# A change to a kernel

A Trainium2 kernel in raw Bass. Each change is traced through the code before it is run; then its result is given, and at the end why.

## The inputs

From the reference program:

~~~python
kernel_name = 'mk_adaln_d1_jaxref_r4_b2f533'
~~~

The reference program's inputs, by name, type and shape:

~~~text
L0_attn_x: float32 [8, 512, 256]
L0_attn_Wq: float32 [256, 256]
L0_attn_bq: float32 [256]
L0_attn_Wk: float32 [256, 256]
L0_attn_bk: float32 [256]
L0_attn_Wv: float32 [256, 256]
L0_attn_bv: float32 [256]
L0_attn_Wo: float32 [256, 256]
L0_attn_bo: float32 [256]
L0_attn_token_positions: int32 [512]
L0_ffn_switch_w: float32 [256, 8]
L0_ffn_switch_b: float32 [8]
L0_ffn_w1: float32 [8, 256, 1024]
L0_ffn_b1: float32 [8, 1024]
L0_ffn_w2: float32 [8, 1024, 256]
L0_ffn_b2: float32 [8, 256]
L0_c: float32 [8, 256]
L0_wmod: float32 [256, 1536]
~~~

## The kernel

This version passes the check below. Parts that the changes do not touch are left out, as marked.

~~~python
import concourse.bass as bass
from concourse import mybir
from contextlib import ExitStack, nullcontext
from math import prod
F32 = mybir.dt.float32
F16 = mybir.dt.float16
BF16 = mybir.dt.bfloat16
I32 = mybir.dt.int32
ALU = mybir.AluOpType
ACT = mybir.ActivationFunctionType
AX = mybir.AxisListType
B, S, D = 8, 512, 256
H = 16
DK = D // H
P = 128
QT = S // P
NT = B * QT
KC = D // P
# ... lines 19 to 21 left out
HG = 4
G = H // HG
NU = B * G
HW = 64
# ... lines 26 to 30 left out
LEAD = 5
# ... lines 32 to 36 left out
LAG = 7
# ... lines 38 to 52 left out
EXP_UPTO = [1 + max(i for i, s in enumerate(EXP_SHOTS) if s[0] == kb) for kb in range(QT)]
P_AT = [HG * sum(S - P * k for k in range(kb)) for kb in range(QT + 1)]
def ge(eng, sem, count):
    if isinstance(count, int) and count <= 0:
        return
    eng.wait_ge(sem, count)
def build(nc, x, wq, bq, wk, bk, wv, bv, wo, bo, switch_w, switch_b, w1, b1, w2, b2, c, wmod,
          rope_cos, rope_sin, out):
    with ExitStack() as whole:
        sems = {}
        def sem(name):
            if name not in sems:
# ... lines 65 to 71 stand in the diff
        ident = sb("ident", [P, P])
        sw_b = sb("sw_b", [P, E])
        w_dram = nc.dram_tensor("w_dram", [E, P, 2, 2 * KC * F], F16, kind="Internal").ap()
        attention_part(nc, sem, x, wq, bq, wk, bk, wv, bv, wo, bo, c, wmod, rope_cos, rope_sin, switch_w, switch_b,
                       w1, w2, row_dram, mods_dram, w_dram, logits, ident, sw_b)
        routed_part(nc, sem, ident, sw_b, logits, b1, b2, row_dram, w_dram, out)
def attention_part(nc, sem, x, wq, bq, wk, bk, wv, bv, wo, bo, c, wmod, rope_cos, rope_sin, switch_w, switch_b,
                   w1, w2, row_dram, mods_dram, w_dram, logits, ident, sw_b):
    with ExitStack() as ctx:
        def sb(name, shape, dt=F32):
            return ctx.enter_context(nc.sbuf_tensor(name, shape, dt))
        def bank(name):
            return ctx.enter_context(nc.psum_tensor(name, [P, 512], F32))
        def bank_pair(name):
            return ctx.enter_context(nc.psum_tensor(name, [P, 2, 512], F32))
        xs = sb("xs", [P, 2, QT, D])
# ... lines 88 to 94 stand in the diff
        row_eps = sb("row_eps", [P, 2])
        row_rstd = sb("row_rstd", [P, 2])
        h_tr = sb("h_tr", [P, QT, KC, P])
# ... lines 98 to 104 left out
        h_t = sb("h_t", [P, KC, P])
# ... lines 106 to 113 left out
        prob = sb("prob", [P, 2, P_AT[QT]])
# ... lines 115 to 118 left out
        att_t = sb("att_t", [P, QT, KC, P])
        raw = sb("raw", [P, 2, PIECE])
        halves = sb("halves", [P, 2, 2 * PIECE], F16)
        gated = sb("gated", [P, D])
        w_qkv = sb("w_qkv", [P, KC, 3 * D])
# ... lines 124 to 130 stand in the diff
        ps_a, ps_b = bank("ps_a"), bank("ps_b")
        ps_max, ps_sc = bank_pair("ps_max"), bank_pair("ps_sc")
        ps_pv, ps_nd = bank("ps_pv"), bank("ps_nd")
        nat = prob[:, 0, 0:3 * KC * D].rearrange("p (w c i) -> p w c i", w=3, c=KC)
        nat_o = prob[:, 1, 0:KC * D].rearrange("p (c i) -> p c i", c=KC)
        wmod_sb = prob[:, 0, 1536:1536 + KC * 6 * D].rearrange("p (c n) -> p c n", c=KC)
        c_sb = prob[0:B, 1, 512:512 + D]
# ... lines 138 to 147 stand in the diff
        rows_v = row_dram[:, 0:2 * D].rearrange("(b t p) d -> b p t d", t=QT, p=P)
        def piece_raw(m):
            e, c = m // 8, m % 8
# ... lines 151 to 162 left out
            return both[:, :, 0, :], both[:, :, 1, :], both, stored[:, 2 * (c - 4):2 * (c - 3), :, :]
        raw_loaded, w_scaled, w_hi, w_lo, w_stored = ([sem(f"{n}{m}") for m in range(2)] for n in
# ... lines 165 to 170 stand in the diff
        row_stats, row_mv_done, row_var, row_rs = sem("row_stats"), sem("row_mv_done"), sem("row_var"), sem("row_rs")
        hat_done, scaled_done, h_done = sem("hat_done"), sem("scaled_done"), sem("h_done")
        htr_ps, htr_kept = sem("htr_ps"), sem("htr_kept")
        logit_ps, logit_t_kept, logit_tp, logits_kept = (sem("logit_ps"), sem("logit_t_kept"), sem("logit_tp"),
                                                         sem("logits_kept"))
        w_loaded, wo_loaded, mod_loaded, c_loaded = sem("w_loaded"), sem("wo_loaded"), sem("mod_loaded"), sem("c_loaded")
        bias_loaded, rope_loaded = sem("bias_loaded"), sem("rope_loaded")
        bias_spread = sem("bias_spread")
        idents_done, consts_done = sem("idents_done"), sem("consts_done")
        wt_ps, wt_kept, c_exp_done, silu_done = sem("wt_ps"), sem("wt_kept"), sem("c_exp_done"), sem("silu_done")
        ct_ps, ct_kept, mod_ps, mod_kept = sem("ct_ps"), sem("ct_kept"), sem("mod_ps"), sem("mod_kept")
        gates_ps, gates_done, gates_saved = sem("gates_ps"), sem("gates_done"), sem("gates_saved")
# ... lines 183 to 198 left out
        o_ps, gated_done, x1_done = sem("o_ps"), sem("gated_done"), sem("x1_done")
        block = ctx.enter_context(nc.Block())
        def place(n):
            return (n // QT) % 2, n % QT
        def lead_banks(T):
            return (ps_b[:, :], ps_a[:, :]) if T % 2 == (LEAD - 1) % 2 else (ps_sc[:, 1, :], ps_sc[:, 0, :])
        tail_banks = (ps_a, ps_b, ps_sc[:, 0, :], ps_sc[:, 1, :])
        @block.sync
# ... lines 207 to 214 stand in the diff
            sp.dma_start(wmod_sb[:, :, 0:2 * D], wmod_v[:, :, 0:2 * D]).then_inc(mod_loaded, 16)
            sp.dma_start(cos_t[:, :, :], rope_cos.rearrange("(t p) d -> p t d", p=P)).then_inc(rope_loaded, 16)
# ... lines 217 to 222 stand in the diff
            sp.wait_ge(bias_split, 3)
            for n in range(3):
                sp.dma_start(bias3[n:n + 1, :].rearrange("a (r e) -> a r e", e=64), bias_parts[:, n, :]).then_inc(bias_spread, 16)
            sp.dma_start(xs[:, 1, :, :], x_v[1]).then_inc(xs_loaded[1], 16)
# ... lines 227 to 233 stand in the diff
            def store_rows(b):
                sp.wait_ge(x1_done, QT * (b + 1))
                sp.wait_ge(h_done, QT * (b + 1))
                sp.dma_start(rows_v[b], rows[:, b % 2, :, :]).then_inc(rows_stored[b % 2], 16)
            def load_xr(b):
                sp.wait_ge(rows_stored[b % 2], 16 * (b // 2))
                sp.dma_start(rows[:, b % 2, :, D:2 * D], x_v[b]).then_inc(xr_loaded[b % 2], 16)
            def spread_gate(b):
                sp.dma_start(row_dram[b * S:(b + 1) * S, AT_GATE:AT_GATE + D],
                             mods_dram[0, b, :].partition_broadcast(S)).then_inc(gate_rows_saved, 16)
            def load_piece(m):
                ge(sp, w_lo[m % 2], m // 2)
# ... lines 246 to 256 left out
            sp.wait_ge(gates_done, 1)
            sp.dma_start(mods_dram.rearrange("g b d -> b g d"), mod_r).then_inc(gates_saved, 16)
# ... lines 259 to 261 left out
            for U in range(NU):
                for m in (2 * U, 2 * U + 1):
                    if m + 2 < 2 * NU:
                        load_piece(m + 2)
                    store_piece(m)
                if U % 4 == 1 and U // 4 + 3 < B:
# ... lines 268 to 275 left out
            for b in range(NU // 4 - 2, B):
                store_rows(b)
            for half in range(2):
                sp.wait_ge(rows_stored[half], 16 * (B // 2))
                sp.wait_ge(w_stored[half], 16 * NU)
            sp.wait_ge(gate_rows_saved, 16 * B)
        @block.gpsimd
        def _(pool):
# ... lines 284 to 290 left out
            nc.gpsimd.memset(ones3[:, :], 1.0).then_inc(consts_done, 1)
# ... lines 292 to 303 left out
            def rotate(T):
                par, t = place(T)
                pool.wait_ge(rope_done, 3 * T + 3)
                ge(pool, hi_done, 2 * T)
                ge(pool, lo_done, 2 * T)
                nc.gpsimd.tensor_tensor(rot[:, :], rot_a[:, :], rot_b[:, :], ALU.add).then_inc(rot_done, 1)
                q_v = q_aug[:, par, t, :].rearrange("p (h w) -> p h w", w=HW)
                nc.gpsimd.memset(q_v[:, :, 3 * DK:3 * DK + 1], 0.0).then_inc(row_cleared, 1)
            def clear_future(U, kb):
                pool.wait_ge(exp_done, NSHOT * U + EXP_UPTO[kb])
                diag = prob[:, U % 2, P_AT[kb]:P_AT[kb + 1]].rearrange("p (h q) -> p h q", h=HG)[:, :, 0:P]
# ... lines 315 to 320 left out
            def row_hat(Y):
                par, t = place(Y)
                at = Y % 2
                if t == 0:
                    ge(pool, rows_stored[par], 16 * (Y // (2 * QT)))
                pool.wait_ge(row_rs, Y + 1)
                nc.gpsimd.tensor_scalar(rows[:, par, t, 0:D], rows[:, par, t, D:2 * D], row_mv[:, at, 0:1], row_rstd[:, at:at + 1],
                                        ALU.subtract, ALU.mult).then_inc(hat_done, 1)
            def row_modulate(Y):
                par, t = place(Y)
                if t == 0:
                    pool.wait_ge(mods_loaded[par], 16 * (Y // (2 * QT) + 1))
                h = rows[:, par, t, 0:D]
                pool.wait_ge(hat_done, Y + 1)
# ... lines 335 to 340 stand in the diff
                nc.gpsimd.tensor_tensor(lo, piece_raw(m)[0], hi, ALU.subtract).then_inc(w_lo[m % 2], 1)
            rstd_of(0)
# ... lines 343 to 363 left out
            for T in range(LEAD):
                rotate(T)
                if T + 2 <= LEAD:
# ... lines 367 to 372 stand in the diff
                if T + 1 < NT:
                    rstd_of(T + 1)
                clear_future(U, 1)
# ... lines 376 to 381 stand in the diff
                    row_hat(U - QT - 1)
                    row_modulate(U - QT - 1)
# ... lines 384 to 393 left out
        def _(pe):
            mm = nc.tensor.matmul
            pe.wait_ge(idents_done, 4)
            for _ in range(WARM):
                mm(ps_nd[:, 0:P], ident16[:, :], ident16[:, :], start=True, stop=True)
# ... lines 399 to 404 left out
            def modulation(first_part, ps):
                for n in range(2 * KC):
                    at = first_part * D + n * P
                    for k in range(KC):
# ... lines 409 to 414 stand in the diff
                              start=(n == 0 and k == 0), stop=(k == KC - 1), skip_group_check=True)
                return last
            pe.wait_ge(silu_done, 1)
            for k in range(KC):
                last = nc.tensor.transpose(ps_b[:, k * B:(k + 1) * B], c_silu[:, k * P:(k + 1) * P], ident[0:B, 0:B])
            last.then_inc(ct_ps, 1)
            pe.wait_ge(w_loaded, 48)
            for n, ps in enumerate((ps_sc[:, 0, :], ps_sc[:, 1, :], ps_max[:, 0, :])):
                weight_transposes(nat[:, n, :, :], ps)
            def x_transposes(T, ps, divided=0):
                pe.wait_ge(xhat_done, T + 1)
                ge(pe, att_done, divided)
# ... lines 427 to 429 left out
            def project_qk(T, k, ps, kept_before):
                if k == 0:
                    pe.wait_ge(ht_done, KC * T + KC)
                    ge(pe, qt_kept, kept_before)
                    mm(ps, ones3[:, :], bias3[:, 0:2 * D], start=True, stop=False)
                last = mm(ps, h_t[:, k, :], w_qkv[:, k, 0:2 * D], start=False, stop=(k == KC - 1))
                if k == KC - 1:
# ... lines 437 to 445 stand in the diff
                pe.wait_ge(hi_done, 2 * T + 2)
                pe.wait_ge(lo_done, 2 * T + 2)
# ... lines 448 to 458 left out
            def max_scores(V, s):
                par, g = place(V)
                qt, first, n = MAX_SHOTS[s]
                L = P * (qt + 1)
                if s == 0 and g == 0:
                    pe.wait_ge(qt_kept, V + QT)
                    pe.wait_ge(kt_kept, V + QT)
                ge(pe, max_done, NSHOT * V + s)
                for m in range(n):
                    pair = 2 * g + first + m
                    for j in range(2):
                        rows = slice(HW * j, HW * (j + 1))
                        mm(ps_max[:, j, m * L:(m + 1) * L], q_t[rows, par, pair, qt * P:(qt + 1) * P],
                           k_t[rows, par, pair, 0:L], start=(m == 0), stop=False, skip_group_check=True)
                for side in range(2):
                    for j in range(2):
                        rows = slice(HW * j, HW * (j + 1))
                        at = L - P + HW * side
                        o = ps_max[:, j, 0:n * L].rearrange("p (m l) -> p m l", m=n)[:, :, at:at + HW]
                        last = mm(o, tri_w[rows, side, :], tri[rows, 0:n, :], start=False, stop=(side == 1),
                                  skip_group_check=True)
                last.then_inc(max_ps, 1)
            def shift_rows(V):
                par, g = place(V)
                pe.wait_ge(negmax_done, V + 1)
                ge(pe, exp_done, NSHOT * V)
# ... lines 485 to 490 left out
            def scores(U, s):
                par, g = place(U)
# ... lines 493 to 498 left out
                for m in range(n):
                    pair = 2 * g + first + m
                    for j in range(2):
                        rows = slice(HW * j, HW * (j + 1))
                        last = mm(ps_sc[:, j, m * L:(m + 1) * L], k_t[rows, par, pair, kb * P:(kb + 1) * P],
                                  q_t[rows, par, pair, kb * P:S], start=(m == 0), stop=(m == n - 1),
                                  skip_group_check=True)
                last.then_inc(sc_ps, 1)
            def weigh(U, kb):
                par, g = place(U)
                pe.wait_ge(masked, QT * U + kb + 1)
                L = S - P * kb
                p_kb = prob[:, U % 2, P_AT[kb]:P_AT[kb + 1]].rearrange("p (j m q) -> p j m q", j=2, m=2)
                for m in range(2):
                    for j in range(2):
                        col = 2 * m + j
                        last = mm(ps_pv[32 * col:32 * col + 32, kb * P:S], v_sb[:, par, kb, HG * g + col, :],
                                  p_kb[:, j, m, :], start=(kb == 0), stop=(kb == QT - 1), skip_group_check=True)
                if kb == 0:
                    last.then_inc(pv0_ps, 1)
                if kb == QT - 1:
                    last.then_inc(pv_ps, 1)
            def tokens_first(W):
                pe.wait_ge(u_kept, W + 1)
                ge(pe, att_done, W)
                ge(pe, x1_done, W - QT + 1)
                for qt in range(QT):
                    last = nc.tensor.transpose(ps_nd[:, qt * P:(qt + 1) * P], u_sb[:, W % 2, qt * P:(qt + 1) * P], ident[:, :])
                last.then_inc(den_ps, 1)
            def att_transposes(X, ps):
                par, t = place(X)
                for k in range(KC):
                    last = nc.tensor.transpose(ps[:, k * P:(k + 1) * P], att[:, par, t, k * P:(k + 1) * P], ident[:, :])
                last.then_inc(att_tp, 1)
# ... lines 533 to 541 stand in the diff
                pe.wait_ge(h_done, Z + 1)
                for k in range(KC):
                    last = nc.tensor.transpose(ps[:, k * P:(k + 1) * P], rows[:, par, t, k * P:(k + 1) * P], ident[:, :])
                last.then_inc(htr_ps, 1)
            def logit_products(b, ps):
                pe.wait_ge(htr_kept, QT * (b + 1))
                for k in range(KC):
                    for t in range(QT):
                        last = mm(ps[32 * t:32 * t + 32, 2 * P:3 * P], sw[:, k, :], h_tr[:, t, k, :],
                                  start=(k == 0), stop=(k == KC - 1), skip_group_check=True)
                last.then_inc(logit_ps, 1)
            def logit_transposes(b, ps):
                pe.wait_ge(logit_t_kept, b + 1)
                nc.tensor.transpose(ps[:, 3 * P:4 * P], logit_t[:, :], ident[:, :]).then_inc(logit_tp, 1)
# ... lines 556 to 558 left out
            modulation(0, ps_nd)
# ... lines 560 to 562 left out
            pe.wait_ge(wt_kept, 3)
            for T in range(LEAD):
# ... lines 565 to 567 left out
                project_v(T, ps_v, T - 1)
                if T + 1 < LEAD:
                    x_transposes(T + 1, ps_pv)
# ... lines 571 to 576 stand in the diff
                    k_transposes(T - 1, ps_v)
            q_transposes(LEAD - 1, ps_b[:, :])
# ... lines 579 to 584 stand in the diff
                    pe.wait_ge(mod_rest_loaded, 16)
                    raw_part(ps_pv, 0, 4)
                if s == 1:
                    raw_part(ps_pv, 1, 3).then_inc(mods_ps, 1)
                if s == 2:
                    pe.wait_ge(ht_done, KC * LEAD + KC)
                    raw_part(ps_nd, 0, 5)
                if s == 3:
                    raw_part(ps_nd, 1, 2).then_inc(gates_ps, 1)
            shift_rows(0)
            for U in range(NU):
                T, V, X, Z = U + LEAD, U + 1, U - QT, U - LAG
                for s in range(NSHOT):
                    if V < NU:
# ... lines 599 to 618 stand in the diff
                        if T < NT:
                            project_v(T, ps_a[:, :], T)
                    if s == 3:
                        if U == 0:
                            pe.wait_ge(mods_kept, 1)
                        weigh(U, 0)
                    if s == 4:
                        if X >= 0:
                            pe.wait_ge(att_done, U)
                            ge(pe, x1_done, X)
                            att_transposes(X, ps_nd)
                        weigh(U, 1)
                    if s == 5:
                        if X >= 0:
                            project_out(X, ps_nd)
                        if T < NT:
                            q_transposes(T, ps_b[:, :])
                        if V < NU:
# ... lines 637 to 647 stand in the diff
            h_transposes(NT - LAG, ps_max[:, 1, :])
            pe.wait_ge(exp_done, NSHOT * NU)
            pe.wait_ge(att_done, NU)
            for X in range(NT - QT, NT):
                att_transposes(X, tail_banks[X % QT])
            h_transposes(NT - LAG + 1, ps_max[:, 0, :])
            for X in range(NT - QT, NT):
                project_out(X, tail_banks[X % QT])
            pe.wait_ge(htr_kept, NT - LAG + 1)
            h_transposes(NT - QT - 1, ps_max[:, 1, :])
            logit_products(B - 2, ps_max[:, 1, :])
            logit_transposes(B - 2, ps_max[:, 1, :])
            for X in range(NT - QT, NT):
                pe.wait_ge(htr_kept, X - 1)
                ge(pe, logits_kept, B - 1 if X % 2 else 0)
                h_transposes(X, ps_max[:, X % 2, :])
            logit_products(B - 1, ps_max[:, 0, :])
            logit_transposes(B - 1, ps_max[:, 0, :])
        @block.scalar
        def _(act):
            act.wait_ge(c_loaded, 16)
            nc.scalar.activation(c_exp, c_sb, ACT.Exp, scale=-1.0).then_inc(c_exp_done, 1)
            for n, ps in enumerate((ps_sc[:, 0, :], ps_sc[:, 1, :], ps_max[:, 0, :])):
                act.wait_ge(wt_ps, n + 1)
                nc.scalar.activation(w_qkv[:, :, n * D:(n + 1) * D], ps.rearrange("p (i o) -> p i o", i=KC),
                                     ACT.Copy).then_inc(wt_kept, 1)
            def keep_v(T, ps, after_unit=None):
                par, t = place(T)
# ... lines 676 to 680 left out
            def hi_parts(T):
                par, t = place(T)
# ... lines 683 to 687 left out
                for w, v in ((0, q_v), (1, k_v)):
                    nc.scalar.activation(v, r[:, w, :, None, :].to_broadcast([P, H, 2, DK]), ACT.Copy).then_inc(hi_done, 1)
            def keep_kt(T, ps):
                par, t = place(T)
                act.wait_ge(aug_ps, 2 * T + 2)
                nc.scalar.activation(k_t[:, par, :, t * P:(t + 1) * P],
                                     ps.bitcast(F16).rearrange("p (m q) -> p m q", q=P), ACT.Copy).then_inc(kt_kept, 1)
            def keep_att(X, ps):
                act.wait_ge(att_tp, X + 1)
                nc.scalar.activation(att_t[:, X % QT, :, :].rearrange("p k m -> p (k m)"), ps[:, 0:KC * P], ACT.Copy).then_inc(att_kept, 1)
            def keep_h(Z, ps):
                act.wait_ge(htr_ps, Z + 1)
                nc.scalar.activation(h_tr[:, Z % QT, :, :].rearrange("p k m -> p (k m)"), ps[:, 0:KC * P], ACT.Copy).then_inc(htr_kept, 1)
            def keep_logit_t(b, ps):
                act.wait_ge(logit_ps, b + 1)
                nc.scalar.activation(logit_t[:, :], ps[:, 2 * P:3 * P], ACT.Copy).then_inc(logit_t_kept, 1)
            def keep_logits(b, ps):
                act.wait_ge(logit_tp, b + 1)
                nc.scalar.activation(logits[:, QT * b:QT * (b + 1), :],
                                     ps[:, 3 * P:4 * P].rearrange("p (t e) -> p t e", t=QT)[:, :, 0:E], ACT.Copy).then_inc(logits_kept, 1)
            def keep_shift(V):
                par, g = place(V)
                for m in range(2):
                    act.wait_ge(shift_ps, 2 * V + 1 + m)
                    nc.scalar.activation(q_t[:, par, 2 * g + m, :], ps_sc[:, m, :].bitcast(F16)[:, 0:S], ACT.Copy).then_inc(shift_kept, 1)
            def exps(U, s):
# ... lines 714 to 716 left out
                p_kb = prob[:, U % 2, P_AT[kb]:P_AT[kb + 1]].rearrange("p (j mq) -> p j mq", j=2)
                nc.scalar.activation(p_kb[:, :, first * L:(first + n) * L], ps_sc[:, :, 0:n * L], ACT.Exp,
                                     scale=SCALE).then_inc(exp_done, 1)
            def high_piece(m):
                act.wait_ge(raw_loaded[m % 2], 16 * (m // 2) + 16)
                ge(act, w_stored[m % 2], 16 * (m // 2))
# ... lines 723 to 729 left out
            for T in range(LEAD):
                keep_v(T, lead_banks(T)[1])
                if T == 0:
                    act.wait_ge(wt_ps, 4)
                    nc.scalar.activation(w_o[:, :, :], ps_max[:, 1, :].rearrange("p (i o) -> p i o", i=KC), ACT.Copy).then_inc(wt_kept, 1)
                if T:
                    keep_kt(T - 1, lead_banks(T - 1)[1])
                hi_parts(T)
            keep_kt(LEAD - 1, ps_a[:, :])
            keep_shift(0)
            for U in range(NU):
                T, V, X, Z = U + LEAD, U + 1, U - QT, U - LAG
                if U == 1:
                    act.wait_ge(gates_saved, 16)
# ... lines 744 to 756 stand in the diff
                    if s == 2:
                        high_piece(2 * U)
                    if s == 4 and X >= 0:
                        keep_att(X, ps_nd)
# ... lines 761 to 767 stand in the diff
            for X in range(NT - QT, NT):
                keep_att(X, tail_banks[X % QT])
            keep_h(NT - LAG + 1, ps_max[:, 0, :])
            keep_h(NT - QT - 1, ps_max[:, 1, :])
            keep_logit_t(B - 2, ps_max[:, 1, :])
            keep_logits(B - 2, ps_max[:, 1, :])
            for X in range(NT - QT, NT):
                keep_h(X, ps_max[:, X % 2, :])
            keep_logit_t(B - 1, ps_max[:, 0, :])
            keep_logits(B - 1, ps_max[:, 0, :])
        @block.vector
        def _(dve):
            done = [0]
            def link(ins):
                done[0] += 1
                ins.then_inc(setup_chain, 1)
                dve.wait_ge(setup_chain, done[0])
            one_plus = mod_s[:, 0, :]
            dve.wait_ge(c_exp_done, 1)
# ... lines 787 to 793 stand in the diff
                    dve.wait_ge(bias_split, n + 1)
                    link(nc.vector.tensor_tensor(bias_f[:, :], bias_f[:, :], bias_parts[:, n, :], ALU.subtract))
            def keep_modulation(ps):
                dve.wait_ge(mod_ps, 1)
                nc.vector.tensor_copy(mod_t[:, 0:KC, :], ps[:, 0:KC * B].rearrange("p (n b) -> p n b", b=B)).then_inc(mod_kept, 1)
                nc.vector.tensor_scalar(mod_t[:, KC:2 * KC, :], ps[:, KC * B:2 * KC * B].rearrange("p (n b) -> p n b", b=B),
                                        1.0, None, ALU.add).then_inc(mod_kept, 1)
            def keep_gates():
                dve.wait_ge(gates_ps, 1)
                g = mod_r[:, 0:2, :]
                nc.vector.tensor_copy(g, ps_nd[0:B, :].rearrange("p (g d) -> p g d", g=2)).then_inc(gates_kept, 1)
                dve.wait_ge(gates_kept, 1)
                link(nc.vector.tensor_scalar(mod_s, g, 0.0, 2.0, ALU.is_ge, ALU.mult))
# ... lines 807 to 814 stand in the diff
                nc.vector.tensor_copy(mod_r[:, 3, :], ps_pv[0:B, D:2 * D]).then_inc(mods_kept, 1)
            def statistics(T):
                par, t = place(T)
# ... lines 818 to 823 left out
                nc.vector.tensor_scalar(var_eps[:, :], mean_var[:, 1:2], LN_EPS, None, ALU.add).then_inc(var_done, 1)
            def normalise(T):
                par, t = place(T)
                dve.wait_ge(rstd_done, T + 1)
                nc.vector.tensor_scalar(xhat[:, :], xs[:, par, t, :], mean_var[:, 0:1], rstd[:, :],
                                        ALU.subtract, ALU.mult).then_inc(xhat_done, 1)
            def modulate(T, ps):
                b = T // QT
                dve.wait_ge(xt_ps, T + 1)
                for k in range(KC):
                    nc.vector.tensor_scalar(h_t[:, k, :], ps[:, k * P:(k + 1) * P],
                                            mod_t[:, KC + k, b:b + 1], mod_t[:, k, b:b + 1],
                                            ALU.mult, ALU.add).then_inc(ht_done, 1)
            def rope(T, ps):
# ... lines 838 to 840 left out
                nc.vector.tensor_tensor(rot_a[:, :].rearrange("p (h d) -> p h d", d=DK), qk,
                                        cos_t[:, t, None, :].to_broadcast([P, 2 * H, DK]), ALU.mult).then_inc(rope_done, 1)
# ... lines 843 to 845 left out
                for e in range(2):
                    nc.vector.tensor_tensor(b2[:, :, :, e], qk2[:, :, :, 1 - e],
                                            s2[:, None, :, e].to_broadcast([P, 2 * H, DK // 2]), ALU.mult).then_inc(rope_done, 1)
            def lo_parts(T):
                par, t = place(T)
# ... lines 851 to 856 left out
            def keep_qt(T, ps):
                par, t = place(T)
# ... lines 859 to 861 left out
            def maxima(V, s):
                qt, first, n = MAX_SHOTS[s]
                L = P * (qt + 1)
                dve.wait_ge(max_ps, NSHOT * V + s + 1)
                dst = row_max[:, V % 2, qt, :].rearrange("p (m j) -> p j m", j=2)[:, :, first:first + n]
                nc.vector.tensor_reduce(dst, ps_max[:, :, 0:n * L].rearrange("p j (m l) -> p j m l", m=n),
                                        AX.X, ALU.max).then_inc(max_done, 1)
            def negated(V):
                par, g = place(V)
                dve.wait_ge(max_done, NSHOT * V + NSHOT)
                q_v = q_aug[:, par, :, :].rearrange("p t (h w) -> p t h w", w=HW)
                nc.vector.tensor_scalar(q_v[:, :, HG * g:HG * (g + 1), 3 * DK], row_max[:, V % 2, :, :],
                                        -1.0, None, ALU.mult).then_inc(negmax_done, 1)
            def divide(W):
                par, g = place(W)
                dve.wait_ge(den_ps, W + 1)
                sums = ps_nd[:, :].rearrange("p (t c d) -> p t c d", t=QT, c=HG)
                nc.vector.reciprocal(recip[:, :, :], sums[:, :, :, DK]).then_inc(recip_done, 1)
                dve.wait_ge(recip_done, W + 1)
                nc.vector.tensor_tensor(att[:, par, :, HG * DK * g:HG * DK * (g + 1)].rearrange("p t (c d) -> p t c d", c=HG),
                                        sums[:, :, :, 0:DK], recip[:, :, :, None].to_broadcast([P, QT, HG, DK]),
                                        ALU.mult).then_inc(att_done, 1)
            def residual(X, ps):
                par, t = place(X)
# ... lines 886 to 891 stand in the diff
                x1 = rows[:, par, t, D:2 * D]
                nc.vector.tensor_tensor(x1, x1, gated[:, :], ALU.add).then_inc(x1_done, 1)
            def row_statistics(Y):
                par, t = place(Y)
                at = Y % 2
                dve.wait_ge(x1_done, Y + 1)
                nc.vector.bn_stats(row_bn[:, :], rows[:, par, t, D:2 * D]).then_inc(row_stats, 1)
                dve.wait_ge(row_stats, Y + 1)
                ge(dve, hat_done, Y - 1)
                nc.vector.bn_aggr(row_mv[:, at, :], row_bn[:, :]).then_inc(row_mv_done, 1)
                dve.wait_ge(row_mv_done, Y + 1)
                nc.vector.tensor_scalar(row_eps[:, at:at + 1], row_mv[:, at, 1:2], LN_EPS, None, ALU.add).then_inc(row_var, 1)
            statistics(0)
            dve.wait_ge(ct_ps, 1)
            nc.vector.tensor_copy(c_t, ps_b[:, 0:KC * B].rearrange("p (c b) -> p c b", c=KC)).then_inc(ct_kept, 1)
            normalise(0)
            keep_modulation(ps_nd)
# ... lines 909 to 913 left out
            for T in range(LEAD):
                rope(T, lead_banks(T)[0])
                if T + 1 < LEAD:
                    modulate(T + 1, ps_pv)
                if T + 2 <= LEAD:
                    statistics(T + 2)
                if T:
# ... lines 921 to 926 stand in the diff
            for s in range(NSHOT):
                maxima(0, s)
# ... lines 929 to 932 left out
            for U in range(NU):
                T, V, X = U + LEAD, U + 1, U - QT
                for s in range(NSHOT):
                    if V < NU:
                        maxima(V, s)
                    if s == 0 and X > 0:
                        residual(X - 1, ps_nd)
# ... lines 940 to 950 left out
                if V < NU:
                    negated(V)
# ... lines 953 to 956 left out
                if T + 1 < NT:
                    modulate(T + 1, ps_nd)
            def row_hat(Y):
                par, t = place(Y)
                at = Y % 2
                dve.wait_ge(row_rs, Y + 1)
                if t == 0:
                    ge(dve, rows_stored[par], 16 * (Y // (2 * QT)))
                nc.vector.tensor_scalar(rows[:, par, t, 0:D], rows[:, par, t, D:2 * D], row_mv[:, at, 0:1], row_rstd[:, at:at + 1],
                                        ALU.subtract, ALU.mult).then_inc(hat_done, 1)
            def row_modulate(Y):
                par, t = place(Y)
                h = rows[:, par, t, 0:D]
                dve.wait_ge(hat_done, Y + 1)
                nc.vector.tensor_tensor(h, h, mod_rows[:, par, 1, :], ALU.mult).then_inc(scaled_done, 1)
                dve.wait_ge(scaled_done, Y + 1)
                nc.vector.tensor_tensor(h, h, mod_rows[:, par, 2, :], ALU.add).then_inc(h_done, 1)
            first = NT - QT
            residual(first - 1, ps_nd)
            row_statistics(first - 1)
            divide(NU - 1)
# ... lines 978 to 987 left out
def routed_part(nc, sem, ident, sw_b, logits, b1, b2, row_dram, w_dram, out):
    with ExitStack() as ctx:
        def sb(name, shape, dt=F32):
            return ctx.enter_context(nc.sbuf_tensor(name, shape, dt))
# ... lines 992 to 1034 left out
        earlier, counted = sb("earlier", [P, E, E]), sb("counted", [P, E, E])
# ... lines 1036 to 1066 left out
        def _(sp):
# ... lines 1068 to 1070 left out
            sp.dma_start(b2_rows[:, :, :].rearrange("p e d -> p (e d)"), b2.rearrange("e d -> (e d)").partition_broadcast(P)).then_inc(b2_in, 16)
# ... lines 1072 to 1118 left out
        def _(pe):
            mm = nc.tensor.matmul
            for _ in range(WARM_EARLY):
                mm(ps_h[0][0][:, 0:P], ident[:, :], ident[:, :], start=True, stop=True)
# ... lines 1123 to 1126 left out
            mm(ps_rank[:, 0:NT * E], ahead[:, :], onehot.rearrange("p t e -> p (t e)"), start=True, stop=True)
            for T in range(NT):
                done = mm(ps_rank[:, (T + 1) * E:(NT + 1) * E].rearrange("p (t e) -> p t e", e=E), ones[:, :],
                          onehot[:, T, None, :].to_broadcast([P, NT - T, E]), start=False, stop=True, skip_group_check=True)
# ... lines 1131 to 1212 left out
        def _(act):
# ... lines 1214 to 1218 left out
            for n in range(NB_FIRST):
                nc.scalar.activation(slots[:, n, :], ones[:, 0:1].to_broadcast([P, ROW]), ACT.Copy, scale=0.0).then_inc(slots_clear, 1)
# ... lines 1221 to 1253 left out
        def _(dve):
            done = [0]
            def link(ins):
                done[0] += 1
                ins.then_inc(chain, 1)
                dve.wait_ge(chain, done[0])
# ... lines 1260 to 1268 left out
            tt(onehot, iota_e, first[:, :, None].to_broadcast([P, NT, E]), ALU.is_equal).then_inc(onehot_done, 1)
# ... lines 1270 to 1293 left out
            nc.vector.scalar_tensor_tensor(out=slot_row, in0=slot_tile, scalar=-float(P), in1=slot_f,
                                           op0=ALU.mult, op1=ALU.add).then_inc(in_tile_done, 1)
            tt(parts[:, :, 0, :], in_tile[:, :, :], tile_no[:, :, None].to_broadcast([P, NT, NSLOT_T]), ALU.mult).then_inc(tile_part_done, 1)
            dve.wait_ge(in_tile_done, 1)
            for n in range(4):
                sl = slice(n * NT // 4, (n + 1) * NT // 4)
                tt(in_row[:, sl, :], slot_row[:, sl, None].to_broadcast([P, NT // 4, P]),
                   iota_r[:, None, :].to_broadcast([P, NT // 4, P]), ALU.is_equal).then_inc(in_row_done, 1)
# ... lines 1302 to 1306 left out
            ts(token[:, :], token_f, -float(P), None, ALU.add).then_inc(slots_found, 1)
# ... lines 1308 to 1311 left out
            ts(need_e[:, :], expert_f, float(E - 1), 1.0, ALU.min, ALU.add).then_inc(experts_found, 1)
            def p_quarter(n):
                sl = slice(n * NT // 4, (n + 1) * NT // 4)
                for a in range(3):
                    tt(p_parts[:, sl, a, :], in_tile[:, sl, :], p_half[:, a, sl, None].to_broadcast([P, NT // 4, NSLOT_T]),
                       ALU.mult).then_inc(p_parts_done, 1)
# ... lines 1318 to 1343 left out
            def keep_y(j):
# ... lines 1345 to 1347 left out
                nc.vector.tensor_tensor(y[:, j % 2, :], ps_y[j % 2][:, D:2 * D], row, ALU.add).then_inc(summed, 1)
                dve.wait_ge(summed, 2 * j + 1)
                nc.vector.tensor_tensor(y[:, j % 2, :], y[:, j % 2, :], ps_y[j % 2][:, 0:D], ALU.add).then_inc(summed, 1)
                dve.wait_ge(summed, 2 * j + 2)
                nc.vector.scalar_tensor_tensor(out=y[:, j % 2, :], in0=y[:, j % 2, :], scalar=slot_p[:, j:j + 1],
                                               in1=slots[:, j % NB, AT_GATE:AT_GATE + D], op0=ALU.mult, op1=ALU.mult).then_inc(gated, 1)
                dve.wait_ge(gated, j + 1)
                nc.vector.tensor_tensor(y[:, j % 2, :], y[:, j % 2, :], slots[:, j % NB, AT_X1:AT_X1 + D],
                                        ALU.add).then_inc(y_kept, 1)
# ... lines 1357 to 1396 left out
~~~

## The check

Each version is built for the chip and then run in the instruction-level simulator with its race detector on. The run must end, and the outputs must be finite and agree with the reference within bounds. A version can fail by a data race, a semaphore race, a deadlock, NaN or inf, wrong values, a read of memory that it has not written, or a refusal by the build. The simulator fills memory that was never written with NaN and refuses most reads of bytes that still belong to an earlier tile.

## Change 1, to the kernel above

~~~diff
--- before.py
+++ after.py
@@ -65,7 +65,7 @@
                 sems[name] = whole.enter_context(nc.semaphore(name))
             return sems[name]
         row_dram = nc.dram_tensor("row_dram", [B * S, ROW], F32, kind="Internal").ap()
-        mods_dram = nc.dram_tensor("mods_dram", [4, B, D], F32, kind="Internal").ap()
+        mods_dram = nc.dram_tensor("mods_dram", [5, B, D], F32, kind="Internal").ap()
         def sb(name, shape, dt=F32):
             return whole.enter_context(nc.sbuf_tensor(name, shape, dt))
         logits = sb("logits", [P, NT, E])
@@ -88,7 +88,9 @@
         rows = sb("rows", [P, 2, QT, 2 * D])
         ident16 = sb("ident16", [P, P], F16)
         mod_t = sb("mod_t", [P, 2 * KC, B])
-        mod_rows = sb("mod_rows", [P, 2, 3, D])
+        mod_rows = sb("mod_rows", [P, 2, 4, D])
+        bv_t = sb("bv_t", [P, KC])
+        bv_all = sb("bv_all", [P, KC, B])
         bn = sb("bn", [P, 6])
         row_bn = sb("row_bn", [P, 6])
         row_mv = sb("row_mv", [P, 2, 2])
@@ -124,7 +126,7 @@
         w_o = sb("w_o", [P, KC, D])
         cos_t = sb("cos_t", [P, QT, DK])
         sin_t = sb("sin_t", [P, QT, DK])
-        bias3 = sb("bias3", [3, 4 * D], BF16)
+        bias3 = sb("bias3", [3, 2 * D], BF16)
         ones3 = sb("ones3", [3, P], BF16)
         tri_w = sb("tri_w", [P, 2, P], BF16)
         tri = sb("tri", [P, 2, HW], BF16)
@@ -138,10 +140,11 @@
         c_exp = prob[0:B, 1, 768:768 + D]
         c_silu = prob[0:B, 1, 1024:1024 + D]
         c_t = prob[:, 1, 1280:1280 + KC * B].rearrange("p (c b) -> p c b", c=KC)
-        mod_r = prob[0:B, 1, 1536:1536 + 4 * D].rearrange("p (g d) -> p g d", g=4)
-        mod_s = prob[0:B, 1, 2560:2560 + 2 * D].rearrange("p (g d) -> p g d", g=2)
-        mod_m = prob[0:B, 1, 3072:3072 + 2 * D].rearrange("p (g d) -> p g d", g=2)
-        BR = 4 * D // 64
+        mod_r = prob[0:B, 1, 1536:1536 + 5 * D].rearrange("p (g d) -> p g d", g=5)
+        mod_s = prob[0:B, 1, 2816:2816 + 2 * D].rearrange("p (g d) -> p g d", g=2)
+        mod_m = prob[0:B, 1, 3328:3328 + 2 * D].rearrange("p (g d) -> p g d", g=2)
+        bo_rows = prob[0:B, 1, 3840:3840 + D]
+        BR = 2 * D // 64
         bias_f = sb("bias_f", [BR, 64])
         bias_parts = sb("bias_parts", [BR, 3, 64], BF16)
         x_v = x.rearrange("b (t p) d -> b p t d", p=P)
@@ -165,6 +168,8 @@
                                                       ("raw_loaded", "w_scaled", "w_hi", "w_lo", "w_stored"))
         xs_loaded = [sem("xs_loaded0"), sem("xs_loaded1")]
         xr_loaded = [sem("xr_loaded0"), sem("xr_loaded1")]
+        const_loaded, bv_spread, const_ps, const_added, const_kept = (sem("const_loaded"), sem("bv_spread"), sem("const_ps"),
+                                                                     sem("const_added"), sem("const_kept"))
         mods_loaded = [sem("mods_loaded0"), sem("mods_loaded1")]
         rows_stored = [sem("rows_stored0"), sem("rows_stored1")]
         sw_loaded, sw_b_loaded, sw_cleared = sem("sw_loaded"), sem("sw_b_loaded"), sem("sw_cleared")
@@ -207,8 +212,8 @@
         def _(sp):
             sp.dma_start(c_sb, c).then_inc(c_loaded, 16)
             sp.dma_start(xs[:, 0, :, :], x_v[0]).then_inc(xs_loaded[0], 16)
-            for n, b_ in enumerate((bq, bk, bv, bo)):
-                sp.dma_start(bias_f[n * BR // 4:(n + 1) * BR // 4, :], b_.rearrange("(a n) -> a n", n=64)).then_inc(bias_loaded, 16)
+            for n, b_ in enumerate((bq, bk)):
+                sp.dma_start(bias_f[n * BR // 2:(n + 1) * BR // 2, :], b_.rearrange("(a n) -> a n", n=64)).then_inc(bias_loaded, 16)
             for n, w in enumerate((wq, wk, wv)):
                 sp.dma_start(nat[:, n, :, :], w.rearrange("(c p) i -> p c i", p=P)).then_inc(w_loaded, 16)
             wmod_v = wmod.rearrange("(c p) n -> p c n", p=P)
@@ -217,6 +222,8 @@
             sp.dma_start(sin_t[:, :, :], rope_sin.rearrange("(t p) d -> p t d", p=P)).then_inc(rope_loaded, 16)
             sp.dma_start(nat_o, wo.rearrange("(c p) i -> p c i", p=P)).then_inc(wo_loaded, 16)
             sp.dma_start(wmod_sb[:, :, 2 * D:6 * D], wmod_v[:, :, 2 * D:6 * D]).then_inc(mod_rest_loaded, 16)
+            sp.dma_start(bv_t[:, :], bv.rearrange("(c p) -> p c", p=P), allow_slow_non_contiguous=True).then_inc(const_loaded, 16)
+            sp.dma_start(bo_rows, bo.partition_broadcast(B)).then_inc(const_loaded, 16)
             sp.wait_ge(sw_cleared, 1)
             sp.dma_start(sw[:, :, 0:E], switch_w.rearrange("(c p) e -> p c e", p=P)).then_inc(sw_loaded, 16)
             sp.dma_start(sw_b[:, :], switch_b.partition_broadcast(P)).then_inc(sw_b_loaded, 16)
@@ -227,7 +234,7 @@
             for b in range(2):
                 sp.dma_start(rows[:, b, :, D:2 * D], x_v[b]).then_inc(xr_loaded[b], 16)
             def load_mods(b):
-                sp.dma_start(mod_rows[:, b % 2, :, :], mods_dram[1:4, b, :].partition_broadcast(P)).then_inc(mods_loaded[b % 2], 16)
+                sp.dma_start(mod_rows[:, b % 2, :, :], mods_dram[1:5, b, :].partition_broadcast(P)).then_inc(mods_loaded[b % 2], 16)
             def load_xs(b):
                 sp.wait_ge(xhat_done, QT * (b - 1))
                 sp.dma_start(xs[:, b % 2, :, :], x_v[b]).then_inc(xs_loaded[b % 2], 16)
@@ -335,6 +342,13 @@
                 nc.gpsimd.tensor_tensor(h, h, mod_rows[:, par, 1, :], ALU.mult).then_inc(scaled_done, 1)
                 pool.wait_ge(scaled_done, Y + 1)
                 nc.gpsimd.tensor_tensor(h, h, mod_rows[:, par, 2, :], ALU.add).then_inc(h_done, 1)
+            def add_const(X):
+                par, t = place(X)
+                if t == 0:
+                    pool.wait_ge(xr_loaded[par], 16 * (X // (2 * QT) + 1))
+                    pool.wait_ge(mods_loaded[par], 16 * (X // (2 * QT) + 1))
+                x_row = rows[:, par, t, D:2 * D]
+                nc.gpsimd.tensor_tensor(x_row, x_row, mod_rows[:, par, 3, :], ALU.add).then_inc(const_added, 1)
             def low_piece(m):
                 pool.wait_ge(w_scaled[m % 2], m // 2 + 1)
                 hi, lo, _, _ = piece_halves(m)
@@ -367,6 +381,8 @@
                     rstd_of(T + 2)
             for U in range(NU):
                 T = U + LEAD
+                if U >= QT - 1:
+                    add_const(U - QT + 1)
                 clear_future(U, 0)
                 if T < NT:
                     rotate(T)
@@ -376,6 +392,9 @@
                 low_piece(2 * U)
                 clear_future(U, 2)
                 clear_future(U, 3)
+                if U == NU - 1:
+                    for X in range(NT - QT + 1, NT):
+                        add_const(X)
                 low_piece(2 * U + 1)
                 if U >= QT + 1:
                     row_power(U - QT - 1)
@@ -409,6 +428,12 @@
                         last = mm(ps[:, n * B:(n + 1) * B], wmod_sb[:, k, at:at + P], c_t[:, k, :],
                                   start=(n == 0 and k == 0), stop=(k == KC - 1), skip_group_check=True)
                 last.then_inc(mod_ps, 1)
+            def constant_row(ps):
+                pe.wait_ge(wt_kept, 4)
+                pe.wait_ge(bv_spread, 1)
+                for k in range(KC):
+                    last = mm(ps[0:B, 0:D], bv_all[:, k, :], w_o[:, k, :], start=(k == 0), stop=(k == KC - 1))
+                last.then_inc(const_ps, 1)
             def raw_part(ps, n, part):
                 for k in range(KC):
                     last = mm(ps[0:B, n * D:(n + 1) * D], c_t[:, k, :], wmod_sb[:, k, part * D:(part + 1) * D],
@@ -437,9 +462,8 @@
                     last.then_inc(qk_ps, 1)
             def project_v(T, ps, kept_before):
                 ge(pe, kt_kept, kept_before)
-                mm(ps[:, 0:D], ones3[:, :], bias3[:, 2 * D:3 * D], start=True, stop=False)
                 for k in range(KC):
-                    last = mm(ps[:, 0:D], h_t[:, k, :], w_qkv[:, k, 2 * D:3 * D], start=False, stop=(k == KC - 1))
+                    last = mm(ps[:, 0:D], h_t[:, k, :], w_qkv[:, k, 2 * D:3 * D], start=(k == 0), stop=(k == KC - 1))
                 last.then_inc(v_ps, 1)
             def q_transposes(T, ps):
                 par, t = place(T)
@@ -533,9 +557,8 @@
             def project_out(X, ps):
                 pe.wait_ge(att_kept, X + 1)
                 o = ps[:, KC * P:KC * P + D]
-                mm(o, ones3[:, :], bias3[:, 3 * D:4 * D], start=True, stop=False, skip_group_check=True)
                 for k in range(KC):
-                    last = mm(o, att_t[:, X % QT, k, :], w_o[:, k, :], start=False, stop=(k == KC - 1), skip_group_check=True)
+                    last = mm(o, att_t[:, X % QT, k, :], w_o[:, k, :], start=(k == 0), stop=(k == KC - 1), skip_group_check=True)
                 last.then_inc(o_ps, 1)
             def h_transposes(Z, ps):
                 par, t = place(Z)
@@ -571,6 +594,8 @@
                 if T == 0:
                     pe.wait_ge(wo_loaded, 16)
                     weight_transposes(nat_o, ps_max[:, 1, :])
+                if T == 2:
+                    constant_row(ps_max[:, 1, :])
                 if T:
                     ps_q, ps_v = lead_banks(T - 1)
                     q_transposes(T - 1, ps_q)
@@ -579,6 +604,7 @@
             k_transposes(LEAD - 1, ps_a[:, :])
             x_transposes(LEAD, ps_nd)
             pe.wait_ge(consts_done, 24)
+            pe.wait_ge(const_kept, 1)
             for s in range(NSHOT):
                 max_scores(0, s)
                 if s == 0:
@@ -599,20 +625,20 @@
                         max_scores(V, s)
                     scores(U, s)
                     if s == 0 and U:
+                        weigh(U - 1, 2)
                         weigh(U - 1, 3)
+                    if s == 1 and Z > 0 and Z % QT == 0:
+                        pe.wait_ge(gated_done, X)
+                        logit_products(Z // QT - 1, ps_nd)
                     if s < KC and T < NT:
                         project_qk(T, s, ps_b[:, :], T)
-                    if s == 0 and Z >= 0:
+                    if s == 1 and Z >= 0:
+                        if Z > 0 and Z % QT == 0:
+                            logit_transposes(Z // QT - 1, ps_nd)
                         pe.wait_ge(gated_done, X)
                         h_transposes(Z, ps_nd)
-                    if s == 1 and Z >= 0:
-                        pe.wait_ge(htr_kept, Z + 1)
-                        if Z % QT == QT - 1:
-                            logit_products(Z // QT, ps_nd)
-                        if Z % QT == 0 and Z:
-                            logit_transposes(Z // QT - 1, ps_nd)
                     if s == 2:
-                        ge(pe, logit_t_kept, (Z + 1) // QT)
+                        ge(pe, htr_kept, Z + 1)
                         ge(pe, logits_kept, Z // QT)
                         if U:
                             tokens_first(U - 1)
@@ -637,11 +663,11 @@
                             shift_rows(V)
                         if T < NT:
                             k_transposes(T, ps_a[:, :])
-                        weigh(U, 2)
                         if T + 1 < NT:
                             if U == 0:
                                 pe.wait_ge(gates_kept, 1)
                             x_transposes(T + 1, ps_nd, U)
+            weigh(NU - 1, 2)
             weigh(NU - 1, 3)
             tokens_first(NU - 1)
             pe.wait_ge(max_done, NSHOT * NU)
@@ -744,13 +770,14 @@
                 for s in range(NSHOT):
                     exps(U, s)
                     if s == 0 and U:
+                        if U - 1 + LEAD < NT and U % G != G - 1:
+                            keep_kt(U - 1 + LEAD, ps_a[:, :])
                         keep_u(U - 1)
-                    if s == 0 and Z >= 0:
+                    if s == 1 and Z > 0 and Z % QT == 0:
+                        keep_logit_t(Z // QT - 1, ps_nd)
+                        keep_logits(Z // QT - 1, ps_nd)
+                    if s == 1 and Z >= 0:
                         keep_h(Z, ps_nd)
-                    if s == 1 and Z >= 0 and Z % QT == QT - 1:
-                        keep_logit_t(Z // QT, ps_nd)
-                    if s == 1 and Z > 0 and Z % QT == 0:
-                        keep_logits(Z // QT - 1, ps_nd)
                     if s == 3 and T < NT:
                         keep_v(T, ps_a[:, :], U if U % G == G - 1 else None)
                         hi_parts(T)
@@ -761,7 +788,7 @@
                 high_piece(2 * U + 1)
                 if V < NU:
                     keep_shift(V)
-                if T < NT:
+                if T < NT and V % G == G - 1:
                     keep_kt(T, ps_a[:, :])
             keep_u(NU - 1)
             keep_h(NT - LAG, ps_max[:, 1, :])
@@ -787,7 +814,7 @@
             link(nc.vector.tensor_scalar(c_exp, c_exp, 1.0, None, ALU.add))
             link(nc.vector.reciprocal(one_plus, c_exp))
             nc.vector.tensor_tensor(c_silu, c_sb, one_plus, ALU.mult).then_inc(silu_done, 1)
-            dve.wait_ge(bias_loaded, 64)
+            dve.wait_ge(bias_loaded, 32)
             for n in range(3):
                 nc.vector.tensor_copy(bias_parts[:, n, :], bias_f[:, :]).then_inc(bias_split, 1)
                 if n < 2:
@@ -807,8 +834,8 @@
                 link(nc.vector.tensor_scalar(mod_m, g, -1.0, None, ALU.mult))
                 link(nc.vector.tensor_tensor(mod_m, mod_m, g, ALU.max))
                 link(nc.vector.tensor_scalar(mod_m, mod_m, ADA_MIN, None, ALU.max))
-                nc.vector.scalar_tensor_tensor(out=g, in0=mod_s, scalar=-1.0, in1=mod_m, op0=ALU.add,
-                                               op1=ALU.mult).then_inc(gates_done, 1)
+                link(nc.vector.scalar_tensor_tensor(out=g, in0=mod_s, scalar=-1.0, in1=mod_m, op0=ALU.add, op1=ALU.mult))
+                nc.vector.tensor_tensor(mod_r[:, 4, :], mod_r[:, 4, :], mod_r[:, 1, :], ALU.mult).then_inc(gates_done, 1)
             def keep_mods():
                 dve.wait_ge(mods_ps, 1)
                 link(nc.vector.tensor_scalar(mod_r[:, 2, :], ps_pv[0:B, 0:D], 1.0, None, ALU.add))
@@ -886,6 +913,7 @@
                 if t == 0:
                     dve.wait_ge(xr_loaded[par], 16 * (X // (2 * QT) + 1))
                     dve.wait_ge(mods_loaded[par], 16 * (X // (2 * QT) + 1))
+                dve.wait_ge(const_added, X + 1)
                 dve.wait_ge(o_ps, X + 1)
                 nc.vector.tensor_tensor(gated[:, :], ps[:, KC * P:KC * P + D], mod_rows[:, par, 0, :], ALU.mult).then_inc(gated_done, 1)
                 dve.wait_ge(gated_done, X + 1)
@@ -921,6 +949,13 @@
                     keep_qt(T - 1, lead_banks(T - 1)[0])
                 if T + 2 <= LEAD:
                     normalise(T + 2)
+                if T == 1:
+                    dve.wait_ge(const_loaded, 32)
+                    nc.vector.tensor_copy(bv_all[:, :, :], bv_t[:, :, None].to_broadcast([P, KC, B])).then_inc(bv_spread, 1)
+                if T == 3:
+                    dve.wait_ge(const_ps, 1)
+                    nc.vector.tensor_tensor(mod_r[:, 4, :], ps_max[0:B, 1, 0:D], bo_rows, ALU.add).then_inc(const_kept, 1)
+                    dve.wait_ge(const_kept, 1)
                 lo_parts(T)
             keep_qt(LEAD - 1, ps_b[:, :])
             modulate(LEAD, ps_nd)
~~~

### Trace

1. Hunks in order.
   - `mods_dram` grows to 5 groups.
   - `mod_rows` grows to 4 rows; `bv_t` and `bv_all` are new.
   - `bias3` shrinks to `2 * D`.
   - `mod_r` grows to 5 groups, `mod_s` and `mod_m` move in `prob[0:B, 1, ...]`; `bo_rows` is added; `BR` is 8.
   - Five semaphores `const_*` and `bv_spread` are added.
   - SP: two bias loads, new loads of `bv_t` and `bo_rows`, `load_mods` takes `1:5`.
   - Pool: `add_const` in the loop and at the end.
   - PE: `constant_row`; the bias matmuls leave `project_v` and `project_out`; a `const_kept` wait.
   - PE loop: `weigh(U, 2)` moves to the next unit; logit work and `h_transposes` move into s == 1 on `ps_nd`.
   - ACT: `keep_kt` is deferred; `keep_logit_t`, `keep_logits`, `keep_h` all at s == 1.
   - DVE: bias wait 32, product into `mod_r[:, 4]`, a `const_added` wait, setup at T == 1 and T == 3.

2. Setup addresses. `mod_r` covers 1536..2816, `mod_s` 2816..3328, `mod_m` 3328..3840, `bo_rows` 3840..4096. Each row of `prob` has 4 * (512 + 384 + 256 + 128) = 5120 elements. `c_t` ends at 1296 and `nat_o` at 512. There is no overlap. The first exps to use index 1 are those of U = 1, behind `act.wait_ge(gates_saved, 16)`. The bias rows are 0:4 and 4:8, and 2 * 16 = 32 matches the wait. Net SBUF growth is 2048 + 8 + 64 - 1024 bytes, about 1.1 KiB; the total cannot be formed from the printed lines.

3. Constant row. Is `bv @ wo + bo` formed before use? `bv_spread` comes at DVE T == 1 after `const_loaded` 32. PE at T == 2 waits for it and for `wt_kept` 4, which is ACT's evacuation of `w_o` from `ps_max[:, 1, :]`. DVE T == 1 needs transposes issued at PE T <= 1, so no cycle forms. DVE T == 3 reads the bank after `const_ps`, and PE waits `const_kept` before `max_scores(0, 0)` writes it. `mod_r[:, 1]` is the attention gate (part 2), and the product follows a linked write of it. Softmax weights sum to one, so moving `bv` past the attention is algebraically sound.

4. `add_const` counts. U = 3..31 gives X = 0..28, and the extras give 29, 30, 31: 32 increments in order. `residual(X)` waits X + 1. For X = 4b the pool needs row and modulation loads at U = 4b + 3. Could SP be stuck behind the pool? The reload of batch b needs `h_done` 4b - 4, whose last row is Y = 4b - 5, modulated at pool U = 4b, before the new wait. SP's exact issue place is in lines 268 to 275, left out, so no failure is shown there.

5. Removed bias matmuls. `start=(k == 0)` now opens each group, in the bank where the bias matmul opened it. Per the Trainium skill's PSUM page, the first matmul clears the bits of bank × quadrants and overwrites, so the sums are right.

6. `weigh(U - 1, 2)` now precedes `weigh(U - 1, 3)` at s == 0, and the last pair follows the loop. `pv_ps` is still on kb 3, so `keep_u` reads complete sums. The exps of U + 1, which reuse the same `prob` half, follow `sc_ps` of later scores. `v_sb` slot 2 is rewritten only after a later `project_v`. This closes.

7. Deferred `keep_kt`. U = 0 keeps T = 5 at U = 1. U = 2 has V % 4 == 3 and keeps T = 7 at once. U = 3 keeps T = 8 at U = 4. U = 26 keeps T = 31 at once. Nothing is doubled or lost. `max_scores(4, 0)` at PE U = 3 waits `kt_kept` 8, met by the immediate copy at U = 2. `project_v(T)` at s == 2 waits `kt_kept` T, met after exps(U, 0). No deadlock.

8. `ps_nd` at s == 1, first logit trip U = 11: Z = 4, X = 7, b = 0. PE waits `gated_done` 7; `logit_products(0, ps_nd)` waits `htr_kept` 4 and writes columns 256:384. `project_qk(16, 1, ...)` goes to `ps_b`. `modulate(16)` has left `ps_nd`, since `project_qk(16, 0, ...)` waited for `ht_done`. So the products themselves are ordered.

9. Next, `logit_transposes(0, ps_nd)` waits `logit_t_kept` 1, which ACT gives after exps(11, 1) and `keep_logit_t`; PE issued scores(11, 1) before, so no cycle. It writes columns 384:512 and increments `logit_tp`. ACT then runs `keep_logits(0, ps_nd)`: `act.wait_ge(logit_tp, b + 1)` and an activation that reads `ps[:, 3 * P:4 * P]` on all partitions.

10. What does PE do meanwhile? The following lines are `pe.wait_ge(gated_done, X)`, already met in step 8, and `h_transposes(4, ps_nd)`, whose printed wait is `pe.wait_ge(h_done, Z + 1)`. Row 4 is modulated by the pool at U = 9. It does not depend on ACT reading logits. The transposes then write `ps_nd[:, 0:256]` on all partitions. Is there a `logits_kept` wait between? The only one is `ge(pe, logits_kept, Z // QT)` at s == 2, after the transposes. `logit_tp` orders the read after the logit transpose, not before the next PE write.

11. Columns differ, 0:256 against 384:512, but both lie in one 2 KiB bank on the same quadrants. The Trainium skill's PSUM page says a TensorE write and a ScalarE read of one bank × quadrant at once collide even at disjoint columns, and that the guard must be by bank. The old loop put `logit_transposes` after `htr_kept` Z + 1 and kept `logits_kept` before the next writer. The tail still has `ge(pe, logits_kept, B - 1 if X % 2 else 0)` before its bank is reused. The same gap recurs at U = 15, 19, 23, 27 and 31.

12. Remaining part of s == 1: `keep_h(Z)` follows `keep_logits` on ACT, and s == 2 waits `htr_kept` Z + 1 before `tokens_first`. That part is ordered, and the logit values themselves would be right, since the columns are disjoint.

13. Weighing: the setup, the constant fold and the deferred copies are closed as far as printed; the reload place on SP stays unseen. The unordered pair of `keep_logits` reading `ps_nd` and `h_transposes` writing it exists on every schedule from U = 11, and the start of both hangs on the same `logit_tp` moment. The forecast is a report of a PSUM bank conflict there.

Verdict before the run: it fails with a data race (chance of passing: 12 in 100).

### Result

The version failed with a data race.

~~~text
PsumBankConflict: PSUM bank conflict (core 0): Activation READ(ps_nd) and the earlier PE WRITE(ps_nd) both use PSUM bank 7, partitions 0-31, and nothing orders them: the earlier instruction is PE instruction #1496 and engine Activation is only synchronized with PE instructions through #1494.
Prior Instruction I-3362 :  PE Matmult out=[dt.float32@ps_nd_set+128:[[512, 128], [1, 128]]] in=[dt.float32@ident_set:[[128, 128], [1, 128]], dt.float32@rows_set+2176:[[4096, 128], [1, 128]]] start_tensor_calc=True stop_tensor_calc=True is_transpose=True tile_size=(128, 128) tile_position=(0, 0)  update:S[htr_ps]++1
Current Instruction I-6878 : ACT Activation wait:S[logit_tp]>=1 out=[dt.float32@logits_set:[[256, 128], [1, 32]]] in=[dt.float32@ps_nd_set+384:[[512, 128], [32, 4], [1, 8]], 0, 1, 0] func=ActivationFunctionType.Copy  update:S[logits_kept]++1
~~~

## Trying a fix

Step 10 found this. The PE write to `ps_nd` + 128 from `rows` + 2176 is row 4's second transpose; Activation's read at + 384 is `keep_logits(0, ps_nd)`. `logit_tp` covers PE through #1494, not #1496. A `logits_kept` wait after each `logit_transposes` must precede `h_transposes`.

~~~diff
--- before.py
+++ after.py
@@ -636,4 +636,5 @@
                         if Z > 0 and Z % QT == 0:
                             logit_transposes(Z // QT - 1, ps_nd)
+                            pe.wait_ge(logits_kept, Z // QT)
                         pe.wait_ge(gated_done, X)
                         h_transposes(Z, ps_nd)
~~~

At U = 11 the wait counts 1, which `keep_logits(0)` supplies; at U = 31 it counts 6. Activation reaches that copy through scores and logit work PE has already issued, so no cycle forms, and the wait covers all six trips. The remaining risk is a second fault hidden behind the first, chiefly `add_const` waiting for `xr_loaded` while the SP lines that place the reload are left out. That leaves moderate doubt. Chance of passing: 84 in 100.

The patched version passed the check.

The run confirms that the added wait orders the reported pair; the patched version was not run on a chip. It cures the fault: `Z // QT` is the count that `keep_logits(Z // QT - 1, ps_nd)` raises. It gives up PE's freedom to issue `h_transposes` before that copy ends. The later `ge(pe, logits_kept, Z // QT)` at s == 2 is now redundant. The passing run also ended, so the feared `xr_loaded` wait did not deadlock.

## Why change 1 failed

The Trainium skill's PSUM page decides the case: a TensorE write beside a ScalarE read of one bank and quadrant is a hardware collision even at disjoint columns, with status 1004 and mostly wrong reads. A chip would be harmed whenever the two overlap in time (not run). Before the change, `logits_kept` was awaited at s == 2 before `tokens_first`, the next writer of `ps_nd` after the logit transposes.

The trace in hindsight. The forecast was right, and steps 9 to 11 decided it. Step 13 has a false phrase, "the start of both hangs on the same `logit_tp` moment": only ACT waits on `logit_tp`. PE has no such wait; `h_transposes` simply follows in PE's queue behind `gated_done` and `h_done`. Step 12 is also wrong to infer from disjoint columns that the logit values would be right: on a chip, a read that collides in the bank mostly returns wrong data whatever the columns. The counts recomputed hold: 5120 elements, 32 `add_const` increments, a net 1096 bytes, and U = 15, 19, 23, 27, 31 as later trips. Step 4 left SP's reload place open because those lines are left out; step 6 gives its `v_sb` claim without quoted lines. The patched version keeps the constant fold, the moved `weigh` and the deferred `keep_kt`, which settles those doubts for the simulator only.

To carry over. When matmul or transpose work on a shared PSUM bank is reordered, check that each TensorE write is ordered after every earlier ScalarE or VectorE access to the same bank and quadrant, by that access's own semaphore or by another chain of waits that covers it, even where the columns are disjoint; the semaphore that released the reader does not cover later writes.
